# A change to a kernel

A Trainium2 kernel in raw Bass. Each change is traced through the code before it is run; then its result is given, and at the end why.

## The inputs

The reference program's inputs, by name, type and shape:

~~~text
x: float32 [6250, 128]
src: int32 [200000]
dst: int32 [200000]
edge_type_2: int32 [200000]
edge_type_64: int32 [200000]
edge_weight: float32 [200000]
L0_gnn_W_self: float32 [128, 128]
L0_gnn_b_self: float32 [128]
L0_gnn_W_msg: float32 [128, 128]
L0_gnn_b_msg: float32 [128]
L0_gnn_rel_emb: float32 [64, 128]
L1_gnn_W0: float32 [128, 128]
L1_gnn_b0: float32 [128]
L1_gnn_W1: float32 [128, 128]
L1_gnn_b1: float32 [128]
L1_gnn_attention: float32 [2, 4, 32]
L1_gnn_scale: float32 [2, 4, 32]
L1_gnn_offset: float32 [2, 4, 32]
L2_gnn_W_data: float32 [128, 128]
L2_gnn_b_data: float32 [128]
L2_gnn_W_control: float32 [128, 128]
L2_gnn_b_control: float32 [128]
L2_gnn_W_self: float32 [128, 128]
L2_gnn_b_self: float32 [128]
L3_gnn_W: float32 [128, 128]
L3_gnn_b: float32 [128]
~~~

## The kernel

This version passes the check below. Parts that the changes do not touch are left out, as marked.

~~~python
import concourse.bass as bass
from concourse import mybir
from contextlib import ExitStack
from collections import namedtuple
P = 128
ALU = mybir.AluOpType
ACT = mybir.ActivationFunctionType
AX = mybir.AxisListType
F32 = mybir.dt.float32
F32R = mybir.dt.float32r
BF16 = mybir.dt.bfloat16
I32 = mybir.dt.int32
# ... lines 13 to 25 left out
TOP, TOP_SHIFT = 4, 2
DIG, DIG_SHIFT, DIG_RECIP = 14, 16, 4682
Unit = namedtuple("Unit", "level d part npos ngrp nf w extra")
def gnn_four_layers_kernel(nc, t, out):
    N, D = t["x"].shape
    E = t["src"].shape[0]
    REL = t["L0_gnn_rel_emb"].shape[0]
    RSHIFT = 19
    RECIP = -(-(1 << RSHIFT) // (-(-N // P)))
    NT = -(-N // P)
# ... lines 36 to 41 left out
    ND1 = -(-NT // TOP)
    NX = NT + 1
    RC = NT * NX
    NOB = 56
    MOST = E
    assert D == P and N <= PAD and NT < 64 and COLS % PADS == 0 and REL == 64
    assert GROUPS == DIG * DIG == TOP * NT and -(-E // NOB) * NOB <= SLOTS
    edges_d = nc.dram_tensor("edges", (SLOTS, NF), BF16, kind="Internal").ap()
    QUARTERS = RING = 4
    LONGEST = max(NT * (r + 1) // QUARTERS - NT * r // QUARTERS for r in range(QUARTERS))
    tab_d = nc.dram_tensor("tables", (NX * QUARTERS, P, LONGEST * P), BF16, kind="Internal").ap()
    with ExitStack() as ctx:
        def sb(name, shape, dt, c=ctx):
            return c.enter_context(nc.sbuf_tensor(name, shape, dt))
        def sem(name, c=ctx):
            return c.enter_context(nc.semaphore(name))
# ... lines 58 to 63 left out
        def twice(ap, n):
            return ap.unsqueeze(2).broadcast_to([P, n, 2])
# ... lines 66 to 87 left out
        relw = sb("relw", [REL, P + 1], F32)
        B = sb("B", [P, NT, P], F32)
        terms_at = nc.sbuf_base
        SUMS_BYTES = -(-NT * XW * 4 // 32) * 32
        ROW = 2 * P + 2
        terms = sb("terms", [P, (SUMS_BYTES + NT * ROW * 4) // 2], BF16)
        X = terms[:, 0:NT * 3 * P].rearrange("p (t s d) -> p t s d", s=3, d=P)
        early = terms[:, NT * 3 * P:NT * 6 * P]
        A1 = terms[:, 0:NT * XW * 2].bitcast(F32).rearrange("p (t w) -> p t w", w=XW)
        Xr = nc.alloc_sbuf_tensor_at("Xr", [P, NT, ROW], F32R, offset=terms_at + SUMS_BYTES)
        deg_in = sb("deg_in", [P, NT], F32)
        rel_p = early[:, 0:2 * RC].rearrange("p (c b) -> p c b", b=2)
        spare = early[:, 2 * RC:]
        recs = sb("recs", [P, RC, REC // 4], F32)
        recs_h = recs[:, :, :].bitcast(BF16)
        recs_v = recs_h.rearrange("p c (k x) -> p c k x", k=2)
        edges = terms[:, 0:COLS * NF].rearrange("p (c f) -> p c f", f=NF)
        first = terms[:, COLS * NF:COLS * NF + ND1 * GROUPS * 8].rearrange("p (d f c) -> p d f c", c=GROUPS, f=8)
        with ExitStack() as c1:
            raw = recs[:, :, :].bitcast(I32).rearrange("p c w -> p (c w)")
            psrc, pdst, esrc, edst, ety2 = [raw[:, j * COLS:(j + 1) * COLS] for j in range(5)]
            ew = recs[:, :, :].rearrange("p c w -> p (c w)")[:, 5 * COLS:6 * COLS]
            iota_1 = sb("iota_1", [P, 16], BF16, c1)
            tri_b = sb("tri_b", [P, P], BF16, c1)
# ... lines 112 to 118 stand in the diff
            O = sb("O", [P, 2, 512], BF16, c1)
            R = sb("R", [P, 2, 512], BF16, c1)
            M = sb("M", [P, 512], BF16, c1)
            rank = sb("rank", [P, 2, 32], F32, c1)
            place = sb("place", [P, 2, 32, 2], BF16, c1)
            VO = sb("VO", [P, 2, 32 * 8 * DIG], BF16, c1)
            PM = sb("PM", [P, 2, 32, P], BF16, c1)
            ety64 = PM[:, :, :, :].rearrange("p h n w -> p (h n w)")[:, 0:2 * COLS].bitcast(I32)
            out_hot = sb("out_hot", [P, 2, 16, NTE + P + 2], BF16, c1)
            dego = sb("dego", [NT, P], F32, c1)
            degs = sb("degs", [P, NT], F32, c1)
            valid = sb("valid", [P, 2], F32, c1)
            total_of = sb("total_of", [P, 1], F32, c1)
            junk = out_hot[:, :, :, :].rearrange("p h n w -> p (h n w)")
            WT = sb("WT0", [P, 2, P], F32, c1)
            wnat = sb("wnat0", [P, 3, P], F32, c1)
            relT = sb("relT0", [P, REL], F32, c1)
            bias = sb("bias0", [P, 2, P], F32, c1)
            rel_r = sb("rel_r0", [REL, P], F32, c1)
            xT = sb("xT0", [P, P], F32, c1)
            msg = sb("msg0", [P, P], F32, c1)
            pR = [ps(f"pR{i}", [P, 512], c1) for i in range(2)]
            pV = [ps(f"pV{i}", [P, 512], c1) for i in range(2)]
            pD = ps("pD", [P, 512], c1)
            pL = ps("pL", [P, 3, P], c1)
# ... lines 144 to 153 stand in the diff
                if level == 2 and d == ND1 - 1:
                    w = 4
                if level == 3:
                    for j in range(min(TOP, NT - TOP * d)):
                        if j * NT // (2 * DIG) == part:
                            w, extra = 16, (TOP * d + j, j * NT // DIG % 2, j * NT % DIG)
                npos, ngrp, nf = ((8, 4, 8), (DIG, 2, 7), (DIG, 2, 6))[level - 1]
                return Unit(level, d, part, npos, ngrp, nf, w, extra)
            units = [unit_of(1, 0, n) for n in range(COLS // 32)]
            A_N = len(units)
            ready = {}
            for d in range(ND1 + 1):
                if d < ND1:
                    units += [unit_of(2, d, r) for r in range(DIG // 2)]
                    ready[d] = len(units)
                if d > 0:
                    units += [unit_of(3, d - 1, r) for r in range(DIG // 2 if d < ND1 else 2)]
            UN = len(units)
            phases = [(0, A_N), (A_N, UN)]
            done_with = {u.d: n + 1 for n, u in enumerate(units) if u.level == 3}
# ... lines 174 to 179 stand in the diff
            def fields_of(n):
                u = units[n]
                held = u.nf + (2 if u.level == 1 else 1)
                return V[:, n % 3, 0:u.npos * u.ngrp * held, :].rearrange("p (f c) b -> p f c b", f=held)
            with nc.Block() as block:
                full = E // COLS
                rest = E - full * COLS
                LOAD = 16 * (len(by_sixteens(full)) + (1 if rest else 0))
                XIN = 16 * (1 + len(by_sixteens(P - 1)))
                def load_edges(eng, tl, name, done):
                    for a, b in by_sixteens(full):
                        eng.dma_start(tl[a:b, 0:COLS], t[name][a * COLS:b * COLS].rearrange("(p c) -> p c", c=COLS)).then_inc(done, 16)
                    if rest:
                        eng.dma_start(tl[full:full + 1, 0:rest], t[name][full * COLS:E].rearrange("(p c) -> p c", p=1)).then_inc(done, 16)
                @block.sync
                def _(sp):
                    sp.wait_ge(pads, 5)
                    for tl, name, done in ((esrc, "src", ends[0]), (edst, "dst", ends[1])):
                        load_edges(sp, tl, name, done)
                    for j, w in enumerate(("L0_gnn_W_msg", "L0_gnn_W_self")):
                        sp.dma_start(wnat[:, j, :], t[w]).then_inc(s_load, 16)
                    sp.dma_start(wnat[0:REL, 2, :], t["L0_gnn_rel_emb"]).then_inc(s_load, 16)
# ... lines 202 to 213 left out
                def _(gp):
# ... lines 215 to 217 left out
                            base=PAD, channel_multiplier=0).then_inc(pads, 1)
                    gp.iota(iota_1[:, :], pattern=[[1, 16]], base=1, channel_multiplier=0,
                            allow_small_or_imprecise_dtypes=True).then_inc(consts, 1)
                    gp.iota(iota_b[:, :], pattern=[[1, 2 * P]], base=0, channel_multiplier=0,
                            allow_small_or_imprecise_dtypes=True).then_inc(consts, 1)
                    gp.memset(tri_b[:, :], 1.0).then_inc(tri_made, 1)
                    gp.wait_ge(tri_made, 1)
                    gp.affine_select(out=tri_b[:, :], in_=tri_b[:, :], compare_op=ALU.is_gt, fill=0.0,
                                     base=0, pattern=[[1, P]], channel_multiplier=-1).then_inc(consts, 1)
                    gp.memset(ones_b[:, :], 1.0).then_inc(consts, 1)
                    gp.memset(zero_b[:, :], 0.0).then_inc(consts, 1)
                    gp.memset(ident_f[:, :], 0.0).then_inc(tri_made, 1)
                    gp.wait_ge(tri_made, 2)
                    gp.affine_select(out=ident_f[:, :], in_=ident_f[:, :], compare_op=ALU.not_equal, fill=1.0,
                                     base=0, pattern=[[-1, P]], channel_multiplier=1).then_inc(consts, 1)
                    gp.wait_ge(consts, 6)
                    gp.memset(B[96:P, N - (P - 1) * NT:NT, :], 0.0).then_inc(s_pad, 1)
                    gp.wait_ge(s_pad, 1)
                    gp.memset(ones_f[:, :], 1.0).then_inc(consts, 1)
                    gp.iota(iota_f[:, :], pattern=[[1, P]], base=0, channel_multiplier=0,
                            allow_small_or_imprecise_dtypes=True).then_inc(consts, 1)
                    gp.memset(one_b[:, :], 1.0).then_inc(consts, 1)
# ... lines 240 to 256 stand in the diff
                    act.wait_ge(ends[0], LOAD)
                    act.wait_ge(ends[1], LOAD)
                    for tl, name in ((ew, "edge_weight"), (ety2, "edge_type_2"), (ety64, "edge_type_64")):
                        load_edges(act, tl, name, loads)
                    act.wait_ge(prep, 3)
                    act.activation(edges[:, :, F_SL], psrc, ACT.Copy, bias=1.0).then_inc(fields, 1)
                    act.activation(edges[:, :, F_TS], esrc, ACT.Copy).then_inc(fields, 1)
                    act.wait_ge(prep, 6)
                    act.activation(edges[:, :, F_DL], pdst, ACT.Copy, bias=1.0).then_inc(fields, 1)
                    act.activation(edges[:, :, F_TD], edst, ACT.Copy).then_inc(fields, 1)
                    act.wait_ge(prep, 11)
                    act.activation(edges[:, :, F_D1], psrc, ACT.Copy, bias=1.0).then_inc(fields, 1)
                    act.activation(edges[:, :, F_D2], pdst, ACT.Copy, bias=1.0).then_inc(fields, 1)
                    act.activation(edges[:, :, F_D3], edst, ACT.Copy, bias=1.0).then_inc(fields, 1)
                    def double(n):
                        u = units[n]
                        cols = u.npos * u.ngrp
                        if n >= 3:
                            act.wait_ge(s_val, n - 2)
                            act.wait_ge(s_outhot, 2 * min(n - 2, A_N))
                        if u.level == 1:
                            act.activation(fields_of(n), edges[:, u.part * 32:(u.part + 1) * 32, 0:10].rearrange("p c f -> p f c").unsqueeze(3).broadcast_to([P, 10, 32, 2]), ACT.Copy).then_inc(s_dup, 1)
                        elif u.level == 2:
                            act.wait_ge(s_ev, A_N)
                            held = first[:, u.d, :, :].rearrange("p f (a g) -> p (f a) g", g=DIG)[:, :, 2 * u.part:2 * u.part + 2]
                            act.activation(V[:, n % 3, 0:cols * 8, :].rearrange("p (a g) b -> p a g b", g=2), held.unsqueeze(3).broadcast_to([P, 8 * DIG, 2, 2]), ACT.Copy).then_inc(s_dup, 1)
                        else:
                            act.wait_ge(s_ev, ready[u.d])
                            held = second[:, u.d % 2, u.part, :, :, :].rearrange("p f a g -> p (f a g)")
                            act.activation(V[:, n % 3, 0:cols * 7, :], twice(held, cols * 7), ACT.Copy).then_inc(s_dup, 1)
                    def looked(n):
# ... lines 288 to 292 left out
                        act.activation(R[:, n % 2, 0:k], pR[n % 2][:, 0:k], ACT.Copy).then_inc(s_look, 1)
                    def paired(n):
# ... lines 295 to 299 left out
                        act.activation(place[:, n % 2, 0:cols, :], twice(rank[:, n % 2, 0:cols], cols), ACT.Copy).then_inc(s_pair, 1)
                    def evict(n):
                        u = units[n]
                        act.wait_ge(s_out, n + 1)
                        got = pV[n % 2][:, 0:u.ngrp * u.nf * u.w].rearrange("p (g f b) -> p g b f", f=u.nf, b=u.w)
                        if u.level == 1:
                            there = first[:, :, :, 4 * u.part:4 * u.part + 4]
                            act.activation(there, got[:, :, 0:ND1, :].rearrange("p g b f -> p b f g"), ACT.Copy).then_inc(s_ev, 1)
                        elif u.level == 2:
                            if u.d >= 2:
                                act.wait_ge(s_dup, done_with[u.d - 2])
                            for g in range(2):
                                there = second[:, u.d % 2, 0:u.w // 2, :, 2 * u.part + g, :]
                                ins = act.activation(there, got[:, g, :, :].rearrange("p (a b) f -> p a f b", b=2), ACT.Copy)
                            ins.then_inc(s_ev, 1)
                        else:
                            for g in range(2):
                                key = u.d * GROUPS + (2 * u.part + g) * DIG
                                end = min(key + DIG, BUCKETS)
                                turn = min(end, -(-key // NT) * NT) if key % NT else key
                                pieces = [(a, b, a - key) for a, b in ((key, turn), (turn, end)) if a < b]
                                pieces = [(a // NT * NX + a % NT, b - a, at) for a, b, at in pieces]
                                if u.extra is not None and u.extra[1] == g:
                                    pieces.append((u.extra[0] * NX + NT, 1, DIG))
                                for col, k, at in pieces:
                                    part = got[:, g, at:at + k, :]
# ... lines 326 to 331 stand in the diff
                        act.activation(relT[:, :], pW[:, 2 * P:2 * P + REL], ACT.Copy).then_inc(wt_made, 1)
                    act.wait_ge(prep, PREP)
                    act.wait_ge(fields, FIELDS)
                    for a, b in phases:
                        double(a)
                        double(a + 1)
                        looked(a)
                        for n in range(a, b):
                            paired(n)
                            if n > a:
                                evict(n - 1)
                            if n + 1 < b:
                                looked(n + 1)
                            i, sub = slot_of(n)
                            if sub == 1:
                                act.wait_ge(s_tp, i + 1)
                                if i >= 1:
                                    act.wait_ge(s_y, i)
                                act.activation(xT[:, :], pL[:, 0, :], ACT.Copy).then_inc(s_xt, 1)
                            if n + 2 < b:
                                double(n + 2)
                            if n == A_N - 8:
                                weights_turned()
# ... lines 355 to 361 stand in the diff
                        u = units[n]
                        row = u.ngrp * u.w
                        k = u.npos * row
                        pe.wait_ge(s_hot, n + 1)
                        if n >= 2:
                            pe.wait_ge(s_look, n - 1)
                        pe.matmul(pR[n % 2][:, 0:k], tri_b[:, :], O[:, n % 2, 0:k], start=True, stop=False, skip_group_check=True)
                        for j in range(u.npos - 1):
                            m = u.npos - 1 - j
                            mm = pe.matmul(pR[n % 2][:, (j + 1) * row:k].rearrange("p (m r) -> p m r", r=row), ones_b[:, :],
                                           O[:, n % 2, j * row:(j + 1) * row].unsqueeze(1).broadcast_to([P, m, row]), start=False, stop=m == 1, skip_group_check=True)
                        mm.then_inc(s_cnt, 1)
                    def route(n):
                        u = units[n]
                        row = u.nf * u.w
                        pe.wait_ge(s_val, n + 1)
                        pe.wait_ge(s_perm, n + 1)
                        if n >= 2:
                            pe.wait_ge(s_ev, n - 1)
                        values = VO[:, n % 2, 0:u.npos * u.ngrp * row].rearrange("p (f c b) -> p f c b", f=u.nf, b=u.w)
                        for g in range(u.ngrp):
                            for j in range(u.npos):
                                col = j * u.ngrp + g
# ... lines 385 to 387 left out
                    def sources(n):
                        for h in range(2):
                            pe.wait_ge(s_outhot, 2 * n + h + 1)
# ... lines 391 to 393 left out
                            mm.then_inc(s_outadd, 1)
                    pe.wait_ge(consts, 11)
                    for a, b in phases:
                        count(a)
                        for n in range(a, b):
                            if n + 1 < b:
                                count(n + 1)
                            if n == A_N - 10:
# ... lines 402 to 404 left out
                                pe.transpose(pW[:, 2 * P:2 * P + REL], wnat[0:REL, 2, :], ident_f[0:REL, 0:REL]).then_inc(turned, 1)
                            if n == A_N + 4:
                                pe.wait_ge(wt_made, 2)
                                pe.matmul(pW[0:REL, 0:P], relT[:, :], WT[:, 0, :], start=True, stop=True).then_inc(s_wt, 1)
                            i, sub = slot_of(n)
                            if sub == 0:
                                pe.wait_ge(s_xin, XIN)
                                pe.wait_ge(s_xt, i)
                                pe.transpose(pL[:, 0, :], B[:, i, :], ident_f[:, :]).then_inc(s_tp, 1)
                            if sub == 1:
                                pe.wait_ge(s_xt, i + 1)
                                if i >= 1:
                                    pe.wait_ge(s_lin, (i - 1) * LIN + 2)
                                for w in range(2):
                                    mm = pe.matmul(pL[:, 1 + w, :], xT[:, :], WT[:, w, :], start=True, stop=True)
                                mm.then_inc(s_y, 1)
                            if n == A_N + 20 + 8:
                                pe.wait_ge(s_deg, 1)
                                pe.transpose(pW[:, P:P + NT], dego[:, :], ident_f[0:NT, 0:NT]).then_inc(s_deg, 1)
# ... lines 424 to 426 left out
                    pe.wait_ge(s_valid, 2)
                    for k in range(2):
                        mm = pe.matmul(pD[:, 0:1], ones_f[:, :], valid[:, k:k + 1], start=k == 0, stop=k == 1)
                    mm.then_inc(s_total, 1)
                @block.vector
                def _(v):
# ... lines 433 to 440 left out
                    def place_and_tile(p, e):
                        link(v.tensor_scalar(p, e, float(RECIP), None, ALU.mult))
                        link(v.tensor_scalar(p, p, RSHIFT, None, ALU.logical_shift_right))
                        link(v.scalar_tensor_tensor(out=e, in0=p, scalar=-float(NT), in1=e, op0=ALU.mult, op1=ALU.add))
# ... lines 445 to 450 left out
                    link(v.scalar_tensor_tensor(out=esrc, in0=psrc, scalar=-float(TOP), in1=esrc, op0=ALU.mult, op1=ALU.add))
                    link(v.scalar_tensor_tensor(out=edst, in0=esrc, scalar=float(NT), in1=edst, op0=ALU.mult, op1=ALU.add))
                    link(v.tensor_scalar(pdst, edst, float(DIG_RECIP), None, ALU.mult))
                    v.tensor_scalar(pdst, pdst, DIG_SHIFT, None, ALU.logical_shift_right).then_inc(s_link, 1)
                    v.wait_ge(s_link, 1)
                    link(v.scalar_tensor_tensor(out=edst, in0=pdst, scalar=-float(DIG), in1=edst, op0=ALU.mult, op1=ALU.add))
# ... lines 457 to 461 left out
                    v.tensor_scalar(ety2, ety2, 0.0, float(REL), ALU.not_equal, ALU.mult).then_inc(s_link, 1)
                    v.tensor_scalar(ety64, ety64, 0.0, float(REL - 1), ALU.max, ALU.min).then_inc(s_link, 1)
                    v.wait_ge(s_link, 3)
# ... lines 465 to 467 left out
                    v.memset(relx[:, :, :], 0.0).then_inc(s_link, 1)
# ... lines 469 to 478 left out
                    def ranks(n):
# ... lines 480 to 494 left out
                        v.scalar_tensor_tensor(out=o[:, :, DIG], in0=r, scalar=float(P), in1=o[:, :, b], op0=ALU.is_ge, op1=ALU.mult).then_inc(s_more, 1)
                        v.wait_ge(s_more, mores[0])
                        v.scalar_tensor_tensor(out=r, in0=o[:, :, DIG], scalar=-float(P), in1=r, op0=ALU.mult, op1=ALU.add).then_inc(s_rank, 1)
                        v.tensor_tensor(o[:, :, b], o[:, :, b], o[:, :, DIG], ALU.subtract).then_inc(s_more, 1)
                        mores[0] += 1
                    def linear(n, step):
                        i, sub = slot_of(n)
                        after_last = sub == 0 and i >= 1 or (n == LIN_AT + 3 * NT)
                        if step == 0 and after_last:
                            i = (n - LIN_AT) // 3 - 1
                            v.wait_ge(s_lin, i * LIN + 6)
                            v.tensor_tensor(X[:, i, 2, :], msg[:, :], X[:, i, 1, :], ALU.subtract).then_inc(s_lin, 1)
# ... lines 507 to 510 left out
                        if step == 0:
                            v.wait_ge(s_y, i + 1)
                            if i >= 1:
                                v.wait_ge(s_lin, i * LIN)
                            v.tensor_tensor(msg[:, :], pL[:, 1, :], bias[:, 0, :], ALU.add).then_inc(s_lin, 1)
                            v.tensor_tensor(own_x, own_x, pL[:, 2, :], ALU.add).then_inc(s_lin, 1)
                        if step == 1:
                            if i == 0:
                                v.wait_ge(s_stored, 16)
                            v.wait_ge(s_lin, i * LIN + 2)
                            v.tensor_scalar(X[:, i, 0, :], msg[:, :], 1.0, None, ALU.mult).then_inc(s_lin, 1)
                        if step == 2:
                            v.wait_ge(s_lin, i * LIN + 3)
                            v.tensor_tensor(msg[:, :], msg[:, :], X[:, i, 0, :], ALU.subtract).then_inc(s_lin, 1)
                            v.tensor_tensor(own_x, own_x, bias[:, 1, :], ALU.add).then_inc(s_lin, 1)
                        if step == 3:
                            v.wait_ge(s_lin, i * LIN + 5)
                            v.tensor_scalar(X[:, i, 1, :], msg[:, :], 1.0, None, ALU.mult).then_inc(s_lin, 1)
                    def degrees(n):
                        if n == A_N + 20 + 4:
                            v.wait_ge(s_outadd, 2 * A_N)
                            v.tensor_copy(dego[:, :], pD[0:NT, 0:P]).then_inc(s_deg, 1)
                        if n == A_N + 20 + 11:
                            v.wait_ge(s_deg, 2)
                            v.tensor_scalar(degs[:, :], pW[:, P:P + NT], 1.0, None, ALU.add).then_inc(s_deg, 2)
                        if n == A_N + 20 + 18:
                            v.wait_ge(s_deg, 5)
                            v.reciprocal(deg_out[:, :], degs[:, :]).then_inc(s_deg, 1)
                    def relations(n):
                        steps = (lambda: v.tensor_copy(relw[:, 0:P], pW[0:REL, 0:P]),
                                 lambda: v.tensor_copy(relx[0:REL, 0, :], pW[0:REL, 0:P]),
                                 lambda: v.tensor_tensor(rel_r[:, :], pW[0:REL, 0:P], relx[0:REL, 0, :], ALU.subtract),
                                 lambda: v.tensor_copy(relx[0:REL, 1, :], rel_r[:, :]),
                                 lambda: v.tensor_tensor(relx[0:REL, 2, :], rel_r[:, :], relx[0:REL, 1, :], ALU.subtract))
                        k = n - (A_N + 8)
                        if 0 <= k < len(steps):
                            if k == 0:
                                v.wait_ge(s_wt, 1)
                            v.wait_ge(s_link, 4 + k)
                            steps[k]().then_inc(s_link, 1)
                    def counted(k, a, b):
                        v.scalar_tensor_tensor(out=junk[:, 0:b - a], in0=recs_v[:, a:b, 1, 0], scalar=0.0, in1=one_b[:, 0:1].broadcast_to([P, b - a]),
                                               op0=ALU.is_ge, op1=ALU.mult, accum_out=valid[:, k:k + 1]).then_inc(s_valid, 1)
                    def sources(n):
                        for h in range(2):
                            if n >= 1:
                                v.wait_ge(s_outadd, 2 * n + h - 1)
                            for at, w, field in ((0, NTE, F_TS), (NTE, P + 2, F_SL)):
# ... lines 559 to 564 stand in the diff
                        for n in range(a, b):
                            u = units[n]
                            cols = u.npos * u.ngrp
                            v.wait_ge(s_look, n + 1)
                            if n >= 1:
                                v.wait_ge(s_rank, n)
                            v.tensor_tensor(M[:, 0:cols * u.w], O[:, n % 2, 0:cols * u.w], R[:, n % 2, 0:cols * u.w], ALU.mult).then_inc(s_mul, 1)
                            linear(n, 0)
# ... lines 573 to 579 stand in the diff
                            if u.extra is not None:
                                v.wait_ge(s_more, mores[0])
                            pairs = fields_of(n)[:, 0:u.nf, :, :]
                            where = O[:, n % 2, 0:cols * u.w].rearrange("p (n a b) -> p n a b", b=2, a=u.w // 2)
                            v.tensor_tensor(VO[:, n % 2, 0:cols * u.nf * u.w].rearrange("p (f n a b) -> p f n a b", b=2, a=u.w // 2, f=u.nf),
                                            where.unsqueeze(1).broadcast_to([P, u.nf, cols, u.w // 2, 2]),
                                            pairs.unsqueeze(3).broadcast_to([P, u.nf, cols, u.w // 2, 2]), ALU.mult).then_inc(s_val, 1)
                            linear(n, 3)
                            degrees(n)
                            relations(n)
                            v.wait_ge(s_pair, n + 1)
                            equal(v, PM[:, n % 2, 0:cols, :], place[:, n % 2, 0:cols, :], cols, P).then_inc(s_perm, 1)
                            if n < A_N:
                                sources(n)
                            if n == done_with[ND1 - 3] + 3:
# ... lines 595 to 602 stand in the diff
                    v.tensor_scalar(shut[:, :], total_of[:, :], -4096.0, None, ALU.mult).then_inc(s_total, 1)
                    v.tensor_scalar(n_over[:, :], total_of[0:1, :], float(E), None, ALU.mult)
                    v.wait_ge(s_total, 3)
                    v.tensor_scalar(iota_own[:, :], iota_b[:, :], shut[:, 0:1], None, ALU.subtract)
        A = sb("A", [P, NT, XW], F32)
        sl_f = sb("sl_f", [P, RC], F32)
        DEPTH = 2
        NI = -(-E // NOB)
        NJ = NOB // (2 * PAIR)
        carved = [0]
        def carve(words):
            carved[0] += words
            return sl_f[:, carved[0] - words:carved[0]]
        over = carve(NOB * REC // 4)
        over_h = over.bitcast(BF16).rearrange("p (c h) -> p c h", h=REC // 2)
        over_v = over_h.rearrange("p c (k x) -> p c k x", k=2)
        over_in = carve(NOB * NF // 2)[0:1, :].bitcast(BF16).rearrange("p (c f) -> p c f", f=NF)
        over_sl = carve(NOB)
        over_rel = over_sl.bitcast(BF16).rearrange("p (c b) -> p c b", b=2)
        over_t = carve(NOB)
        tiles = sb("tiles", [1, NOB, 2], U8)
        G7 = max(d for d in range(1, 9) if NT % d == 0)
        NB = NT // G7
# ... lines 626 to 650 left out
        def aggregate_shared(mode, name, acc):
# ... lines 652 to 656 left out
            with ExitStack() as c:
# ... lines 658 to 672 left out
                with nc.Block() as block:
                    if mode == "relation":
                        @block.gpsimd
                        def _(gp):
                            gp.memset(acc[:, 0:NT // 2, :], 0.0).then_inc(s_clear, 1)
                    @block.vector
                    def _(v):
# ... lines 680 to 684 left out
                        def codes(o):
# ... lines 686 to 692 left out
                            kind = over_v[:, :, 1, 3]
# ... lines 694 to 699 left out
                            if mode == "relation":
                                link(v.tensor_scalar(over_t[:, :], kind, float(REL), -float(REL), ALU.is_ge, ALU.mult))
                                link(v.tensor_tensor(over_rel[:, :, :], twice(kind, NOB), twice(over_t[:, :], NOB), ALU.add))
                            else:
                                link(v.tensor_scalar(over_t[:, :], kind, float(REL), None, ALU.is_ge))
                                link(v.tensor_copy(kind, over_t[:, :]))
# ... lines 706 to 709 left out
                            if mode == "typed":
                                link(v.scalar_tensor_tensor(out=over_rel[:, :, :], in0=twice(kind, NOB), scalar=float(P), in1=osl,
# ... lines 712 to 771 left out
                    def _(act):
                        act.sem_inc(s_cs, DEPTH)
                        def evacuate(g, par):
                            act.wait_ge(s_c, g + 3)
                            act.wait_ge(s_o, g + 1)
                            act.activation(Cs[:, par, :, :], pC[par][:, :, :], ACT.Copy).then_inc(s_cs, 1)
# ... lines 778 to 795 left out
                    def _(pe):
# ... lines 797 to 857 left out
        def aggregate_own(mode, name, acc, k):
# ... lines 859 to 862 left out
            chunks = NT if by_source else NX
            TN = NX if by_source else NT
# ... lines 865 to 870 left out
            with ExitStack() as c:
                if mode == "weighted":
# ... lines 873 to 876 left out
                    wt = sl_f[:, 2 * room:2 * room + 6 * NX].bitcast(BF16).rearrange("p (h n s b) -> p h n s b", h=2, s=3, b=2)
# ... lines 878 to 900 left out
                rel_n = sb(f"rel_n{name}", [REL, P], F32, c) if mode == "relation" else None
# ... lines 902 to 939 left out
                s_total = sem(f"t_total{name}", c) if mode != "weighted" else None
# ... lines 941 to 952 left out
                s_bare, s_wt = [sem(f"{n}{name}", c) if k == 2 else None for n in ("t_bare", "t_wt")]
# ... lines 954 to 980 left out
                with nc.Block() as block:
                    @block.sync
                    def _(sp):
# ... lines 984 to 1020 left out
                    if k in (1, 2):
                        @block.gpsimd
                        def _(gp):
                            if mode == "weighted":
                                for i in range(NT):
                                    chunk = slice(i * NX, (i + 1) * NX)
                                    if i >= 2:
                                        gp.wait_ge(s_hot, (i - 1) * NQ)
                                    gp.tensor_copy(wt[:, i % 2, :, 0:2, :], recs_h[:, chunk, H_W:H_W + 2].unsqueeze(3).broadcast_to([P, NX, 2, 2]))
                                    gp.tensor_copy(wt[:, i % 2, :, 2, :], twice(recs_h[:, chunk, H_W2], NX)).then_inc(s_wt, 1)
# ... lines 1031 to 1037 left out
                    def _(v):
# ... lines 1039 to 1041 left out
                        def bare_of(Q):
# ... lines 1043 to 1046 left out
                            equal_both_own(v, bare[Q % 3][:, 0:n, :, :], places_of(i * NX + cut[q], n), n, P).then_inc(s_bare, 1)
                        def make(i, q):
# ... lines 1049 to 1057 left out
                            own = bass.DynSlice(cut[q] * NX + (b - 1 if b else NT), n, NX) if by_source else None
                            if mode == "weighted":
# ... lines 1060 to 1063 left out
                                v.wait_ge(s_wt, b + 1)
# ... lines 1065 to 1068 left out
                            elif mode == "plain":
                                ins = equal_both_own(v, places_hot[:, par, 0:n, :, :], places_of(b * NX + cut[q], n), n, P)
                            else:
                                equal(v, h2[:, par, 0:n, :], recs_h[:, own, H_DL:H_DL + 2], n, P, own=True)
                                if mode == "relation":
                                    equal(v, h3[:, par, 0:n, :], rel_p[:, own, :], n, 64, own=True)
# ... lines 1075 to 1078 left out
                        def halve(i):
                            summed(i)
                            if mode == "typed":
                                number = A1[:, tile_of(i), P:P + 1]
                                v.tensor_tensor(number, number, pO[i % SUMS][:, 2 * P:2 * P + 1], ALU.add)
                                v.tensor_reduce(total[:, 1, :], pO[i % SUMS][:, 0:2 * P].rearrange("p (s d) -> p d s", s=2), AX.X, ALU.add).then_inc(s_total, 1)
                            else:
                                if mode == "relation":
                                    v.wait_ge(s_taken, i + 1)
                                v.tensor_reduce(total[:, 0, :], pO[i % SUMS][:, 0:parts * P].rearrange("p (s d) -> p d s", s=parts), AX.X, ALU.add).then_inc(s_total, 1)
# ... lines 1089 to 1096 left out
                        def take(i):
# ... lines 1098 to 1101 left out
                            else:
                                if mode == "relation":
                                    v.wait_ge(s_relm, i + 1)
                                    v.wait_ge(s_total, 2 * i + 1)
                                    degree = acc[:, bass.ds(tile_of(i), 1), P]
                                    v.tensor_tensor(degree, degree, pE[:, P:P + 1], ALU.add)
                                    v.tensor_tensor(total[:, 0, :], total[:, 0, :], pE[:, 0:P], ALU.add).then_inc(s_total, 1)
                                    v.wait_ge(s_total, 2 * i + 2)
                                else:
                                    halve(i)
                                    v.wait_ge(s_total, i + 1)
# ... lines 1113 to 1143 left out
                        def recode():
                            sl = recs_h[:, :, H_SL:H_SL + 2]
                            if k in (2, 3):
                                v.wait_ge(s_hot, TN * NQ)
                                v.scalar_tensor_tensor(out=sl, in0=twice(recs_h[:, :, H_KIND], RC), scalar=float(P) if k == 2 else -float(P), in1=sl,
# ... lines 1149 to 1389 left out
                    def _(act):
                        act.sem_inc(s_cs, PRE)
                        if mode == "weighted":
                            act.activation(Xr[:, :, 2 * P:ROW], one_b[:, :].unsqueeze(1).broadcast_to([P, NT, ROW - 2 * P]), ACT.Copy)
                        def weights():
                            if nW:
                                act.wait_ge(s_written, 1)
                                act.activation(WT[:, :, :], pN[:, 0:nW, :], ACT.Copy).then_inc(s_read, 1)
                        def node(m, tl, q):
# ... lines 1399 to 1404 left out
                            def normal(dst, hf):
                                act.wait_ge(s_scaled, m + 1)
                                lo, hi = HALVES[hf]
                                for j in range(lo, hi):
                                    one = B[:, m * G7 + j, :]
                                    ins = act.activation(one if dst is None else dst[:, j, :], one, ACT.Identity, scale=sd[:, j:j + 1], bias=nb[:, j:j + 1])
                                if hf == 1:
                                    ins.then_inc(s_new, 1)
                            def turned(use, hf):
                                lo, hi = HALVES[hf]
                                act.wait_ge(s_written, pn(m, use + 1))
                                act.activation(xT[:, 0:hi - lo, :], pN[:, 0:hi - lo, :], ACT.Copy).then_inc(s_read, 1)
                            def keep():
                                act.wait_ge(s_new, m + 1)
                                act.activation(B[:, m * G7:(m + 1) * G7, :], W1[:, :, :], ACT.Copy)
# ... lines 1420 to 1439 left out
                            if k == 2:
# ... lines 1441 to 1451 left out
                                if (tl, q) == (3, 3):
                                    act.wait_ge(s_step, m * STEPS[k] + STEPS[k] - 1)
                                    act.activation(Xr[:, m * G7:(m + 1) * G7, 0:P], sqr, ACT.Copy)
                            if k == 3:
                                for u, (hf, source, slot) in enumerate(SPLIT):
# ... lines 1457 to 1459 left out
                                    if source == 0 and tl * NQ + q == slot + 3:
                                        act.wait_ge(s_written, pn(m, 2 * u + 2))
                                        act.activation(acc[:, m * G7 + lo:m * G7 + hi, 0:P], pN[:, 0:hi - lo, :], ACT.Copy).then_inc(s_read, 1)
# ... lines 1463 to 1469 left out
                                for use, at, hf in ((13, (5, 3), 0), (15, (6, 0), 1)):
                                    lo, hi = HALVES[hf]
                                    if (tl, q) == at:
                                        act.wait_ge(s_written, pn(m, use + 1))
                                        for j in range(lo, hi):
                                            ins = act.activation(acc[:, m * G7 + j, 0:P], pN[:, j - lo, :], ACT.Copy, scale=dg[:, j:j + 1])
# ... lines 1476 to 1481 left out
                        def batch(o, m):
                            for tl, i in turns(o):
                                for u in range(U):
                                    n = cut[u + 1] - cut[u]
                                    if mode == "typed":
# ... lines 1487 to 1489 left out
                                        act.activation(kept_r[:, u % 2, 0:n, :], kept[G % RING][:, 0:n, :], ACT.Copy).then_inc(s_kept, 1)
                                    act.wait_ge(s_c, i * U + u + 1 + PRE)
                                    act.wait_ge(s_o, i * U + u - 1 + PRE)
                                    if mode == "relation":
# ... lines 1494 to 1496 left out
                                        act.activation(stored(i, u, 0, n), pC[u % 2][:, 0:n, :], ACT.Copy).then_inc(s_cs, 1)
                                    else:
                                        act.activation(Cs[:, u % 2, 0:n, :], pC[u % 2][:, 0:n, :], ACT.Copy).then_inc(s_cs, 1)
# ... lines 1500 to 1505 left out
                        def relations_turned(i):
                            act.wait_ge(s_relt, i + 1)
                            act.activation(rel_n[:, :], pE[0:REL, 2 * P:3 * P], ACT.Copy).then_inc(s_reln, 1)
# ... lines 1509 to 1515 left out
                        for tl in range(G7):
                            for q in range(NQ):
                                node(NB - 1, tl, q)
                                for b, when in enumerate(((3, 0), (3, 1), (3, 4), (3, 7), (4, 2), (4, 5))):
                                    if k == 3 and (tl, q) == when:
                                        act.wait_ge(s_r, b + 1)
                                        act.activation(Xr[:, b * G7:(b + 1) * G7, 0:P], rests[b % RESTS], ACT.Copy).then_inc(s_x0, 1)
                    @block.tensor
                    def _(pe):
# ... lines 1525 to 1597 left out
                        def batch(o, m):
                            for tl, i in turns(o):
                                for u in range(U):
# ... lines 1601 to 1607 left out
                                    if u == 0:
                                        if i >= SUMS:
                                            if mode == "weighted":
                                                pe.wait_ge(s_taken, i - SUMS + 2)
                                            elif mode == "relation":
                                                pe.wait_ge(s_total, 2 * (i - SUMS) + 1)
                                                pe.wait_ge(s_rel, i - SUMS + 1)
                                            else:
                                                pe.wait_ge(s_total, i - SUMS + 1)
# ... lines 1617 to 1650 left out
                        def turn_relations(i):
# ... lines 1652 to 1654 left out
                            pe.transpose(pE[0:REL, 2 * P:3 * P], rel_t[:, 0:REL], ident_f[:, :]).then_inc(s_relt, 1)
                        def relations(i):
                            pe.wait_ge(s_reln, i + 1)
                            if i >= 1:
                                pe.wait_ge(s_total, 2 * i)
# ... lines 1660 to 1670 left out
        def softmax_weights():
            with ExitStack() as c:
# ... lines 1673 to 1678 left out
                with nc.Block() as block:
                    @block.vector
                    def _(v):
# ... lines 1682 to 1688 left out
                    def _(gp):
# ... lines 1690 to 1692 left out
                    def _(act):
                        act.wait_ge(s_e, 1)
                        act.activation(q, q, ACT.Exp).then_inc(s_ex, 1)
        def split_last_states():
            with ExitStack() as c:
                high = sb("high", [P, G7, P], F32, c)
                T = slice((NB - 1) * G7, NB * G7)
                with nc.Block() as block:
                    @block.vector
                    def _(v):
                        v.tensor_scalar(high[:, :, :].bitcast(I32), A[:, T, 0:P].bitcast(I32), -(1 << 12), None, ALU.bitwise_and).then_inc(s_r, 1)
                        v.wait_ge(s_r, NB)
                        v.tensor_tensor(Xr[:, T, P:2 * P], A[:, T, 0:P], high[:, :, :], ALU.subtract).then_inc(s_x1, 1)
                    @block.scalar
                    def _(act):
                        act.wait_ge(s_r, NB)
                        act.activation(Xr[:, T, 0:P], high[:, :, :], ACT.Copy).then_inc(s_x0, 1)
# ... lines 1710 to 1724 left out
def kernel(**inputs):
# ... lines 1726 to 1731 left out
    for name in _INS:
        a = _np.ascontiguousarray(inputs[name])
        arrays[f"in_{name}"] = a
        args[name] = nc.dram_tensor(f"in_{name}", a.shape, _mybir.dt.from_np(a.dtype), kind="ExternalInput").ap()
    out = nc.dram_tensor("out_0", inputs["x"].shape, _mybir.dt.float32, kind="ExternalOutput").ap()
# ... lines 1737 to 1739 left out
~~~

## The check

Each version is built for the chip and then run in the instruction-level simulator with its race detector on. The run must end, and the outputs must be finite and agree with the reference within bounds. A version can fail by a data race, a semaphore race, a deadlock, NaN or inf, wrong values, a read of memory that it has not written, or a refusal by the build. The simulator fills memory that was never written with NaN and refuses most reads of bytes that still belong to an earlier tile. The race detector takes semaphore waits and drains, with what follows from them, as order. Queue order serves between TensorE's matmuls and transposes, except in the row-tile case below; on another engine it does not order a compute instruction's write after an earlier compute instruction's read, whatever the distance. It also counts as data races, when nothing orders them, two engines on one PSUM bank and 32-partition quadrant, reads included; two matmuls from different row tiles of one tiling mode into one bank and quadrant; and two Pool instructions in which different Q7 cores both read or both write the same 16 partitions, the cores being counted from each operand's start partition. A wait on an engine's compute instruction covers its earlier compute instructions. Most reads of SBUF or PSUM bytes last written under another tensor's name are refused, padding included.

## Change 1, to the kernel above

~~~diff
--- before.py
+++ after.py
@@ -112,7 +112,7 @@
             ones_b = sb("ones_b", [P, P], BF16, c1)
             ones_f = sb("ones_f", [P, P], F32, c1)
             zero_b = sb("zero_b", [P, P], BF16, c1)
-            beyond = sb("beyond", [P, TOP * NX], BF16, c1)
+            beyond = sb("beyond", [P, 2, TOP * NX], BF16, c1)
             shut = sb("shut", [P, 1], F32, c1)
             second = sb("second", [P, 2, DIG // 2, 7, DIG, 2], BF16, c1)
             V = sb("V", [P, 3, 32 * 10, 2], BF16, c1)
@@ -144,10 +144,10 @@
             pW = ps("pW", [P, 512], c1)
             names = ("loads", "pads", "consts", "tri_made", "prep", "fields", "s_pad0", "s_load0", "s_xin0", "s_stored", "turned", "wt_made",
                      "s_dup", "s_hot", "s_cnt", "s_look", "s_mul", "s_rank", "s_more", "s_pair", "s_val", "s_perm", "s_out", "s_ev",
-                     "s_outhot", "s_outadd", "s_deg", "s_tp0", "s_xt0", "s_y0", "s_lin0", "s_link0", "s_wt0", "s_valid", "s_total", "s_kind")
+                     "s_outhot", "s_outadd", "s_deg", "s_tp0", "s_xt0", "s_y0", "s_lin0", "s_link0", "s_wt0", "s_valid", "s_total", "s_kind", "s_type")
             (loads, pads, consts, tri_made, prep, fields, s_pad, s_load, s_xin, s_stored, turned, wt_made,
              s_dup, s_hot, s_cnt, s_look, s_mul, s_rank, s_more, s_pair, s_val, s_perm, s_out, s_ev,
-             s_outhot, s_outadd, s_deg, s_tp, s_xt, s_y, s_lin, s_link, s_wt, s_valid, s_total, s_kind) = [sem(n, c1) for n in names]
+             s_outhot, s_outadd, s_deg, s_tp, s_xt, s_y, s_lin, s_link, s_wt, s_valid, s_total, s_kind, s_type) = [sem(n, c1) for n in names]
             ends = [sem(f"ends{i}", c1) for i in range(2)]
             def unit_of(level, d, part):
                 w, extra = DIG, None
@@ -174,6 +174,9 @@
             LIN, LIN_AT = 7, A_N + 28
             assert LIN_AT + 3 * NT + 1 <= UN
             PREP, FIELDS = 16, 7
+            def kinds_of(d):
+                a, b = d * TOP * NX, min((d + 1) * TOP, NT) * NX
+                return recs_v[:, a:b, 1, 3], beyond[:, d % 2, 0:b - a], rel_p[:, a:b, :], b - a
             def slot_of(n):
                 i, sub = divmod(n - LIN_AT, 3)
                 return (i, sub) if 0 <= i < NT else (None, None)
@@ -240,17 +243,6 @@
                     gp.memset(eps[:, 0:1], 1e-5).then_inc(consts, 1)
                     gp.memset(eps[:, 1:2], 1e-9).then_inc(consts, 1)
                     gp.wait_ge(consts, 11)
-                    for d in range(ND1):
-                        a, b = d * TOP * NX, min((d + 1) * TOP, NT) * NX
-                        kind, high = recs_v[:, a:b, 1, 3], beyond[:, 0:b - a]
-                        gp.wait_ge(s_ev, done_with[d])
-                        gp.wait_ge(s_kind, 3 * d)
-                        gp.tensor_scalar(high, kind, float(REL), -float(REL), ALU.is_ge, ALU.mult).then_inc(s_kind, 1)
-                        gp.wait_ge(s_kind, 3 * d + 1)
-                        gp.tensor_tensor(rel_p[:, a:b, :], twice(kind, b - a), twice(high, b - a), ALU.add).then_inc(s_kind, 1)
-                        gp.wait_ge(s_kind, 3 * d + 2)
-                        gp.tensor_scalar(kind, high, -1.0 / REL, None, ALU.mult).then_inc(s_kind, 1)
-                    gp.wait_ge(s_kind, 3 * ND1)
                 @block.scalar
                 def _(act):
                     act.wait_ge(pads, 5)
@@ -326,6 +318,10 @@
                                     act.activation(recs_v[:, col:col + k, :, 0:2], part[:, :, 0:2].unsqueeze(3).broadcast_to([P, k, 2, 2]), ACT.Copy, bias=-1.0)
                                     ins = act.activation(recs_v[:, col:col + k, :, 2:4].rearrange("p c k x -> p c x k"), part[:, :, 2:6].rearrange("p c (x k) -> p c x k", k=2), ACT.Copy)
                             ins.then_inc(s_ev, 1)
+                    def types(d):
+                        kind, high, _, _ = kinds_of(d)
+                        act.wait_ge(s_kind, 2 * d + 2)
+                        act.activation(kind, high, ACT.Copy, scale=-1.0 / REL).then_inc(s_type, 1)
                     def weights_turned():
                         act.wait_ge(turned, 3)
                         act.activation(WT[:, :, :].rearrange("p w n -> p (w n)"), pW[:, 0:2 * P], ACT.Copy).then_inc(wt_made, 1)
@@ -355,7 +351,14 @@
                             if n == A_N + 20 + 14:
                                 act.wait_ge(s_deg, 4)
                                 act.activation(degs[:, :], degs[:, :], ACT.Sqrt).then_inc(s_deg, 1)
+                            for d in range(ND1):
+                                if n == done_with[d] + 6:
+                                    types(d)
                         evict(b - 1)
+                    for d in range(ND1):
+                        if done_with[d] + 6 >= UN:
+                            types(d)
+                    act.wait_ge(s_type, ND1)
                 @block.tensor
                 def _(pe):
                     def count(n):
@@ -559,6 +562,17 @@
                                 codes = fields_of(n)[:, field, h * 16:(h + 1) * 16, :]
                                 ins = equal(v, out_hot[:, h, :, at:at + w], codes, 16, w)
                             ins.then_inc(s_outhot, 1)
+                    def beyond_of(d):
+                        kind, high, _, _ = kinds_of(d)
+                        v.wait_ge(s_ev, done_with[d])
+                        if d >= 2:
+                            v.wait_ge(s_type, d - 1)
+                            v.wait_ge(s_kind, 2 * d - 2)
+                        v.tensor_scalar(high, kind, float(REL), -float(REL), ALU.is_ge, ALU.mult).then_inc(s_kind, 1)
+                    def relation_of(d):
+                        kind, high, rel, n = kinds_of(d)
+                        v.wait_ge(s_kind, 2 * d + 1)
+                        v.tensor_tensor(rel, twice(kind, n), twice(high, n), ALU.add).then_inc(s_kind, 1)
                     mores = [0]
                     for a, b in phases:
                         hot(a)
@@ -573,7 +587,13 @@
                             if n + 1 < b:
                                 hot(n + 1)
                             linear(n, 1)
+                            for d in range(ND1):
+                                if n == done_with[d] + 3:
+                                    beyond_of(d)
                             ranks(n)
+                            for d in range(ND1):
+                                if n == done_with[d] + 3:
+                                    relation_of(d)
                             linear(n, 2)
                             if n >= 2:
                                 v.wait_ge(s_out, n - 1)
@@ -595,8 +615,13 @@
                                 v.wait_ge(s_ev, done_with[ND1 - 3])
                                 counted(0, 0, (ND1 - 2) * TOP * NX)
                     v.wait_ge(s_ev, UN)
+                    late = [d for d in range(ND1) if done_with[d] + 3 >= UN]
+                    for d in late:
+                        beyond_of(d)
                     v.wait_ge(s_valid, 1)
                     counted(1, (ND1 - 2) * TOP * NX, RC)
+                    for d in late:
+                        relation_of(d)
                     v.wait_ge(s_total, 1)
                     v.tensor_scalar(total_of[:, :], pD[:, 0:1], float(SLOTS) - 0.5, None, ALU.is_lt).then_inc(s_total, 1)
                     v.wait_ge(s_total, 2)
~~~

### Trace

1. Hunks in order.
- `beyond` grows to `[P, 2, TOP * NX]` BF16, slot `d % 2`.
- New semaphore `s_type`.
- `kinds_of(d)` returns `kind = recs_v[:, a:b, 1, 3]`, `high = beyond[:, d % 2, 0:b - a]`, `rel_p[:, a:b, :]`.
- The GpSimd loop goes, with its waits `s_ev >= done_with[d]`, `s_kind >= 3d, 3d+1, 3d+2` and the last `s_kind >= 3 * ND1`.
- ScalarE gains `types(d)`: reads `high`, writes `kind`, increments `s_type`.
- It is called at `n == done_with[d] + 6` or after the loop; then `s_type >= ND1`.
- VectorE gains `beyond_of` (reads `kind`, writes `high`) and `relation_of` (reads both, writes `rel`), each `s_kind += 1`.
- Both are called at `n == done_with[d] + 3`, around `ranks(n)`.
- Late `d` run after the loop, around `counted(1, ...)`.

2. Numbers. `GROUPS == DIG * DIG == TOP * NT` gives 196, NT = 49, ND1 = 13, NX = 50, RC = 2450. With A = A_N: d = 0 adds 7 units, d = 1..12 add 14 each, d = 13 adds 2, so UN = A + 177. `done_with[k]` = A + 21 + 14k for k = 0..11, and `done_with[12]` = A + 177. So `done_with[10]` = A + 161 and `done_with[11]` = A + 175. The last n is A + 176. For VectorE, `done_with + 3 >= UN` holds for d = 11 (A + 178) and d = 12, so late = [11, 12]. For ScalarE, d = 10 runs at A + 167, and 11 and 12 run after the loop. All n lie in the second phase, so each call happens once.

3. `s_kind` in the loop, d = 0..10. VectorE issues beyond_of(d), then relation_of(d). d = 0: values 1, 2. d = 5: 11, 12. d = 10: 21, 22. `relation_of` waits `2 * d + 1`, its own beyond_of; `types` waits `2 * d + 2`, its own relation_of. The write of `kind` by types(d) therefore follows both VectorE reads of it. Reuse of slot `d % 2`: `v.wait_ge(s_type, d - 1)` covers types(d-2), the (d-1)-th increment, and `s_kind >= 2 * d - 2` covers relation_of(d-2). These lines close slot reuse for d = 2..10.

4. Can the in-loop waits cycle? beyond_of(d) at n = dw + 3 needs `s_ev >= dw`, i.e. evict(dw - 1), which ScalarE issues in trip dw after `paired(dw)`; it needs only earlier VectorE trips. types(d) in ScalarE trip dw + 6 needs relation_of in VectorE trip dw + 3, which needs `looked(dw + 3)` from ScalarE trip dw + 2. types(d-2) lies 25 trips before beyond_of(d). Every wait points backwards.

5. `s_kind` in the tail. The code order is now beyond_of(11), beyond_of(12), counted(1), relation_of(11), relation_of(12). The increments are 23 = beyond_of(11), 24 = beyond_of(12), 25 = relation_of(11), 26 = relation_of(12). The formulas assume 23 = beyond 11, 24 = relation 11, 25 = beyond 12, 26 = relation 12.
- beyond_of(11) waits `s_type >= 10`, `s_kind >= 20`: types(9) and relation_of(9), both done in the loop. Slot 1 is free.
- beyond_of(12) waits `s_type >= 11`, `s_kind >= 22`: types(10) at A + 167 and relation_of(10). Slot 0 is free. No deadlock here.
- relation_of(11) waits 23, its own producer.
- relation_of(12) waits 25, which is relation_of(11); a wait on an engine's compute instruction covers its earlier compute instructions, so beyond_of(12) is covered.
- types(12) waits 26, relation_of(12): ordered.

6. Is types(11) ordered after relation_of(11)? `act.wait_ge(s_kind, 2 * d + 2)` is 24, and 24 is reached when beyond_of(12) completes. relation_of(11) is issued later, after `counted(1, ...)`. types(11) writes `kind = recs_v[:, 2200:2400, 1, 3]` (a = 11·200, b = 48·50), and relation_of(11) reads the same elements through `twice(kind, n)`. ScalarE's other waits before it belong to the loop and `evict(UN - 1)`, and VectorE only begins the tail after `v.wait_ge(s_ev, UN)`, so none of them covers relation_of(11). In the other direction relation_of(11) waits only on `s_kind >= 23` and, earlier, `s_valid >= 1` and `s_type >= 11`; types(11) is the 12th increment of `s_type`. The Trainium skill, "Trainium Architecture — The Big Picture", states that engines run in parallel and synchronize only through semaphores. A ScalarE write and a VectorE read of the same bytes stand with no order. In time, `counted(1)` over columns 2200..2450 sits in front of relation_of(11), so the write would probably land first and `rel_p` would be built from 0/1 flags instead of kinds.

7. Is the wait for 24 a semaphore race instead? All increments of `s_kind` come from VectorE, whose queue is strict FIFO according to the Trainium skill, "PSUM — Partial Sum Buffer". Value 24 is always met by the same instruction, so the wait is unambiguous; it is only the wrong instruction.

8. Do `counted` and `types` overlap? `counted` reads `recs_v[:, a:b, 1, 0]`, element 4 of a record if `recs_v` holds four per k, as the slices `0:2` and `2:4` in `evict` suggest; `types` writes x = 3. Index 0 and index 3 are different two-byte elements. counted(0) covers columns 0..2200 at n = A + 164 and types(10) covers 2000..2200 at A + 167; the bytes are disjoint.

9. Write of `rel_p`. It is `terms` from element 49·3·128 = 18816, length 4900. `X` ends at 18816. `edges` and `first` also live in `terms`; COLS and NF are in lines left out, so overlap cannot be computed. relation_of(d) follows `s_ev >= done_with[d]` through beyond_of(d), which orders it after every ScalarE `double` issued before evict(done_with[d] - 1).

10. Operands and ends. `types` is `ACT.Copy` with an immediate scale, SBUF to SBUF, BF16, at two-byte element offsets. The VectorE `tensor_tensor` has both inputs starting at partition 0. `beyond` is written under its own name by beyond_of(d) before each read. Its growth is 400 bytes a partition; the total cannot be formed from the printed lines. `act.wait_ge(s_type, ND1)` needs 13 increments, and 11 + 2 are issued. relation_of(12) is covered by types(12)'s wait, so the removed final wait is replaced.

11. Weighing. The in-loop trips d = 0..10 are ordered and no cycle appears. The tail regroups the increments, so types(11) waits on beyond_of(12) instead of relation_of(11). The missing order exists on every schedule, and the detector should report it at the end of the first block, before wrong `rel_p` values could reach an output. The forecast is a data race on `recs_v[:, 2200:2400, 1, 3]`.

Verdict before the run: it fails with a data race (chance of passing: 4 in 100).

### Result

The version failed with a data race.

~~~text
RaceCondition: Single-core race (core 0)
WRITE(recs) without proper synchronization with prior op READ(recs) which is DVE instruction #1875, but this WRITE is only synchronized with DVE instructions through #1873.
Prior Instruction I-20363 : DVE TensorTensor wait:S[s_kind]>=23 out=[dt.bfloat16@terms_set+23216:[[38228, 128], [1, 400]]] in=[dt.bfloat16@recs_set+17607:[[19600, 128], [8, 200], [0, 2]], dt.bfloat16@beyond_set+200:[[400, 128], [1, 200], [0, 2]]] op=AluOpType.add  update:S[s_kind]++1
Current Instruction I-3522 : ACT Activation wait:S[s_kind]>=24 out=[dt.bfloat16@recs_set+17607:[[19600, 128], [8, 200]]] in=[dt.bfloat16@beyond_set+200:[[400, 128], [1, 200]], 0, -0.015625, 0] func=ActivationFunctionType.Copy  update:S[s_type]++1
~~~

## Trying a fix

Step 6 found this fault. The message's WRITE is types(11), waiting for `s_kind` 24 on ScalarE. Its READ is relation_of(11), DVE instruction #1875, whose own wait is 23, while 24 vouches only through #1873. Each late d must issue its pair of increments together, as `2 * d + 2` assumes.

~~~diff
--- before.py
+++ after.py
@@ -619,8 +619,7 @@
                     for d in late:
                         beyond_of(d)
+                        relation_of(d)
                     v.wait_ge(s_valid, 1)
                     counted(1, (ND1 - 2) * TOP * NX, RC)
-                    for d in late:
-                        relation_of(d)
                     v.wait_ge(s_total, 1)
                     v.tensor_scalar(total_of[:, :], pD[:, 0:1], float(SLOTS) - 0.5, None, ALU.is_lt).then_inc(s_total, 1)
~~~

The tail now increments `s_kind` as beyond_of(11) 23, relation_of(11) 24, beyond_of(12) 25, relation_of(12) 26, so types(11) and types(12) each wait for the last VectorE read of their `kind`. Beside `s_ev`, which `v.wait_ge(s_ev, UN)` has already waited for, beyond_of(12) still needs only `s_type` 11 and `s_kind` 22, both reached without the tail, so no cycle arises. `counted` reads other elements than `types` writes. What remains is a fault in the left-out blocks that the race hid, which seems unlikely. Chance of passing: 90 in 100.

The patched version passed the check.

The run bears out the order given to `s_kind` 23 to 26 in the tail; a chip did not run the patched version. The patch cures the fault. It gives up `counted(1, ...)` as work between each late `beyond_of(d)` and the `relation_of(d)` that waits for it. ScalarE's tail offers another place: a wait for `s_kind` 26 before both late `types(d)` would keep VectorE's grouping (not run).

## Why change 1 failed

The deciding rule comes from the check and the message: a write must be ordered after an earlier read of its bytes by another engine. Here that takes a wait on the reading instruction or on a later one of its engine, directly or through a chain of waits. In the passing kernel `gp.wait_ge(s_kind, 3 * d + 2)` protected this write.

A chip is exposed too: if the write lands first, `kind` holds 0 or 1 and `rel_p[:, 2200:2400, :]` comes out wrong wherever the kind was not 0 (not run).

The trace in hindsight. Step 6 decided it, resting on the increment order counted in step 5. Step 4 speaks of the in-loop waits only and is right there: "types(d-2) lies 25 trips before beyond_of(d)" holds for d = 2 to 10; types(9) at A + 153 and types(10) at A + 167 precede calls made after the loop, so no trip count of 25 applies there. Step 8 inferred four elements per k; the message's stride of 8 confirms it. Steps 9 and 10 left open sizes that rest on left-out lines; the patched version, unchanged there, passed in the simulator.

To carry over. When a wait value is a formula such as `2 * d + 2` over a semaphore that two helpers increment, list the increments in issue order at every call site, the tail after the loop included, and name the instruction that reaches each awaited value.
